# A change to a kernel

A Trainium2 kernel in raw Bass. Each change is traced through the code before it is run; then its result is given, and at the end why.

## The inputs

From the reference program:

~~~python
kernel_name = 'mk_hybrid_d1_jaxref_r8_8fa387'
~~~

The reference program's inputs, by name, type and shape:

~~~text
L0_attn_a_x: float32 [32, 256, 128]
L0_attn_a_Wq: float32 [128, 128]
L0_attn_a_bq: float32 [128]
L0_attn_a_Wk: float32 [128, 128]
L0_attn_a_bk: float32 [128]
L0_attn_a_Wv: float32 [128, 128]
L0_attn_a_bv: float32 [128]
L0_attn_a_Wa: float32 [128, 1]
L0_attn_a_ba: float32 [1]
L0_attn_a_Wb: float32 [128, 1]
L0_attn_a_bb: float32 [1]
L0_attn_a_Wg: float32 [128, 128]
L0_attn_a_bg: float32 [128]
L0_attn_a_Wo: float32 [128, 128]
L0_attn_a_bo: float32 [128]
L0_attn_b_W_in: float32 [128, 772]
L0_attn_b_conv_w: float32 [512, 4]
L0_attn_b_conv_b: float32 [512]
L0_attn_b_dt_bias: float32 [4]
L0_attn_b_A_log: float32 [4]
L0_attn_b_D: float32 [4]
L0_attn_b_norm_w: float32 [256]
L0_attn_b_W_out: float32 [256, 128]
L0_ffn_w_gate: int32 [384, 128]
L0_ffn_w_up: int32 [384, 128]
L0_ffn_w_down: int32 [128, 384]
~~~

## The kernel

This version passes the check below. Parts that the changes do not touch are left out, as marked.

~~~python
import concourse.bass as bass
from concourse import mybir
from contextlib import ExitStack
BATCH, SEQ, DIM = 32, 256, 128
HIDDEN = 384
HEADS, HEAD_DIM, STATE = 4, 64, 128
INNER = HEADS * HEAD_DIM
TAPS = 4
CHUNK = 32
PROJ = 2 * INNER + 2 * STATE + HEADS
P = 128
TILES = BATCH * SEQ // P
GROUP_TILES = 4
GROUP = GROUP_TILES * P
STREAMS = 2
PAIRS = TILES // (GROUP_TILES * STREAMS)
PAIR_COLS = STREAMS * GROUP
BATCHES = GROUP // SEQ
TRI = SEQ + P
LEVELS = 7
FF_BLOCKS = HIDDEN // P
CONV_BLOCKS = (INNER + 2 * STATE) // P
INNER_BLOCKS = INNER // P
PHASES = 4
LN_EPS = 1e-5
RMS_EPS = 1e-5
DEQUANT = 1.0 / 127.0
def constants():
    import numpy as np
    r, c = np.arange(P)[:, None], np.arange(P)[None, :]
    eye = (r == c).astype(np.float32)
    parts = [eye, np.zeros((P, P), np.float32)]
    for level in range(LEVELS):
        n = 2 ** level
        below = (r // (2 * n) == c // (2 * n)) & (r % (2 * n) >= n) & (c % (2 * n) < n)
        parts.append(eye - below.astype(np.float32))
    parts.append(np.broadcast_to((c % CHUNK != 0).astype(np.float32), (P, P)))
    return np.ascontiguousarray(np.concatenate(parts, axis=1))
def build(nc, x_in, Wq, bq, Wk, bk, Wv, bv, Wa, ba, Wb, bb, Wg, bg, Wo, bo,
          W_in, conv_w, conv_b, dt_bias, A_log, D_skip, norm_w, W_out,
          w_gate, w_up, w_down, tables, out):
    f32, i32 = mybir.dt.float32, mybir.dt.int32
    ALU, ACT, AX = mybir.AluOpType, mybir.ActivationFunctionType, mybir.AxisListType
    ds = bass.ds
    ctx = ExitStack()
    with ctx:
        def sb(name, shape, dt=f32):
            return ctx.enter_context(nc.sbuf_tensor(name, shape, dt))
        def sem(name):
            return ctx.enter_context(nc.semaphore(name))
        def upto(n, u):
            return STREAMS * n + u + 1
        paced = []
        def pace(name):
            paced.append(sem(name))
            return paced[-1]
        x_all = sb("x_all", [P, TILES * DIM])
        tab = sb("tab", [P, (3 + LEVELS) * P])
        ident, eye_zero = tab[:, 0:P], tab[:, 0:2 * P]
# ... lines 60 to 79 left out
        aexp_row = sb("aexp_row", [P, HEADS])
        aneg_row = sb("aneg_row", [P, HEADS])
        ff_int = sb("ff_int", [P, 3, HIDDEN], i32)
        ff_raw = sb("ff_raw", [P, 3, HIDDEN])
        gateT, upT = sb("gateT", [P, HIDDEN]), sb("upT", [P, HIDDEN])
        downT = sb("downT", [P, FF_BLOCKS, DIM])
        U = range(STREAMS)
        stats = [sb(f"stats{u}", [P, GROUP_TILES, 6]) for u in U]
        mv = [sb(f"mv{u}", [P, GROUP_TILES, 2]) for u in U]
        carrier = [sb(f"carrier{u}", [P, 1]) for u in U]
        var_eps = [sb(f"var_eps{u}", [P, GROUP_TILES]) for u in U]
        rstd = [sb(f"rstd{u}", [P, GROUP_TILES]) for u in U]
        xn = [sb(f"xn{u}", [P, GROUP]) for u in U]
        xnT = [sb(f"xnT{u}", [P, GROUP]) for u in U]
        ff = [sb(f"ff{u}", [P, 2 * FF_BLOCKS, GROUP]) for u in U]
        silu_g = [ff[u][:, 0:FF_BLOCKS, :] for u in U]
        hidT = [ff[u][:, FF_BLOCKS:, :] for u in U]
        assert LEVELS - 1 == 2 * FF_BLOCKS
        Wlev = [None] + [[ff[u][:, k, :] for u in U] for k in range(LEVELS - 1)]
        ARENA = 20 * GROUP + 64
        arena = [sb(f"arena{u}", [P, ARENA]) for u in U]
        def carver():
            at = [0]
            def carve(cols):
                a, at[0] = at[0], at[0] + cols
                assert at[0] <= ARENA, at[0]
                return [arena[u][:, a:a + cols] for u in U]
            return carve
# ... lines 108 to 125 left out
        DT = GROUP_TILES * HEADS
        ROWS = STREAMS * DT
# ... lines 128 to 130 left out
        z_dt, nabs_dt, e_dt, den_dt, rec_dt, w_dt, w2_dt, acc_dt, relu_dt, dt_dt, dA_dt, decay = small
        decay1 = sb("decay1", [P, DT])
        bank = [[ctx.enter_context(nc.psum_tensor(f"bank{u}_{k}", [P, GROUP], f32)) for k in range(4)]
                for u in U]
        first_x_in, second_x_in, rest_x_in, x_out = (sem(n) for n in ("first_x_in", "second_x_in", "rest_x_in", "x_out"))
        tables_in, attn_in, later_in = sem("tables_in"), sem("attn_in"), sem("later_in")
        consts_set, ff_float, ffT_mm, ffT_done, aexp_done, prep_done = (
            sem("consts_set"), sem("ff_float"), sem("ffT_mm"), sem("ffT_done"), sem("aexp_done"), sem("prep_done"))
        stats_done, mv_done, var_done, rstd_done, xn_done, tr_done, xnT_done, x_done = (
            pace(n) for n in ("stats_done", "mv_done", "var_done", "rstd_done", "xn_done", "tr_done", "xnT_done", "x_done"))
        gate_mm, up_mm, down_mm, silu_done, hid_done = (
            pace(n) for n in ("gate_mm", "up_mm", "down_mm", "silu_done", "hid_done"))
        k_mm, v_mm, ab_mm, q_mm, g_mm, kT_mm, abc_mm, G_mm, w0_mm, corr_mm, WT_mm, PT_mm, OT_mm, y_mm = (
            pace(n) for n in ("k_mm", "v_mm", "ab_mm", "q_mm", "g_mm", "kT_mm", "abc_mm", "G_mm",
                              "w0_mm", "corr_mm", "WT_mm", "PT_mm", "OT_mm", "y_mm"))
        kb_done, v_done, ablog_done, ab_done, q_done, g_done, ksq_done, kss_done, kmax_done, kinv_done, kn_done, kT_done = (
            pace(n) for n in ("kb_done", "v_done", "ablog_done", "ab_done", "q_done", "g_done", "ksq_done", "kss_done",
                              "kmax_done", "kinv_done", "kn_done", "kT_done"))
        gam_done, LTraw_done, LT_done, w0_done, v1_done, WT_done, PT_done, og_done, xb_done = (
            pace(n) for n in ("gam_done", "LTraw_done", "LT_done", "w0_done", "v1_done",
                              "WT_done", "PT_done", "og_done", "xb_done"))
        ms_mm, out_mm, ms_done, rms_done = (pace(n) for n in ("ms_mm", "out_mm", "ms_done", "rms_done"))
        Z_mm, T_mm, R_mm, W_done, T_done, R_done = ([sem(f"{n}{u}") for u in U] for n in
                                                    ("Z_mm", "T_mm", "R_mm", "W_done", "T_done", "R_done"))
        conv_mm, z_mm, xtok_mm, cb_mm, habc_mm, hy_mm = ([sem(f"{n}{u}") for u in U] for n in (
            "conv_mm", "z_mm", "xtok_mm", "cb_mm", "habc_mm", "hy_mm"))
        conv_init, tap_done, xbc_done, sz_done, xt_done, cb_done = ([sem(f"{n}{u}") for u in U] for n in (
            "conv_init", "tap_done", "xbc_done", "sz_done", "xt_done", "cb_done"))
        hgam_done, score_done, ydt_done, yT_done, ysq_done = ([sem(f"{n}{u}") for u in U] for n in (
            "hgam_done", "score_done", "ydt_done", "yT_done", "ysq_done"))
        per_stream = (Z_mm, T_mm, R_mm, W_done, T_done, R_done, conv_mm, z_mm, xtok_mm, cb_mm, habc_mm, hy_mm, conv_init,
                      tap_done, xbc_done, sz_done, xt_done, cb_done, hgam_done, score_done, ydt_done, yT_done, ysq_done)
        W_set, dt_step = [sem(f"W_set{u}") for u in U], sem("dt_step")
        per_pair = dt_mm, e_done, decay_done, decay1_done, dAT_mm, back_mm = [
            sem(n) for n in ("dt_mm", "e_done", "decay_done", "decay1_done", "dAT_mm", "back_mm")]
        ATTN_DMAS = 14
        LATER_DMAS = 8 + CONV_BLOCKS + INNER_BLOCKS + HEADS
        def tile4(ap):
            return ap.rearrange("p (t c) -> p t c", t=GROUP_TILES)
        def cols(k):
            return slice(k * P, (k + 1) * P)
        def strip(b, c):
            a = b * TRI + c * SEQ
            return slice(a, a + SEQ - c * P)
        def diag(t):
            a = (t // 2) * TRI + (t % 2) * SEQ
            return slice(a, a + P)
        def halves(ap, level, which):
            return ap.rearrange("p (q s n) -> p q s n", s=2, n=2 ** level)[:, :, which, :]
        def packed(ap, level):
            return ap.rearrange("p (q n) -> p q n", n=2 ** level)
        def half_cols(t):
            return slice(t * P // 2, (t + 1) * P // 2)
        def nth(n):
            return n + 1
        def taps_upto(i, r, s):
            return TAPS_ALL * i + 2 * (TAPS - 1) * (r // 2) + 2 * (s - 1) + r % 2 + 1
        def group_cols(pair, u):
            return ds(pair * PAIR_COLS + u * GROUP, GROUP)
        SERIES = [1.0 / n for n in range(13, 2, -2)]
        TAPS_ALL = (TAPS - 1) * CONV_BLOCKS
        DT_STEPS = 2 + 6 + len(SERIES) + 3
        CS_STEPS = 3
        def dt_steps(i, n):
            return (DT_STEPS + CS_STEPS) * i + n
        block = ctx.enter_context(nc.Block())
        @block.sync
        def _(sp):
# ... lines 199 to 204 left out
            sp.dma_start(tab[:, :], tables).then_inc(tables_in, 16)
            def load(dst, src, loaded):
                sp.dma_start(dst, src).then_inc(loaded, 16)
            def column(v):
                return v.rearrange("(p a) -> p a", a=1)
            def row(v):
                return v.rearrange("(a n) -> a n", a=1).partition_broadcast(P)[:, 0, :]
# ... lines 212 to 250 left out
        def _(pool):
# ... lines 252 to 256 left out
            def ln_rstd(k, u):
                pool.wait_ge(mv_done, upto(k + 1, u))
                nc.gpsimd.tensor_tensor(var_eps[u][:, :], mv[u][:, :, 1], eps_cols[:, :], ALU.add).then_inc(var_done, 1)
                pool.wait_ge(var_done, upto(k + 1, u))
                nc.gpsimd.tensor_tensor(rstd[u][:, :], var_eps[u][:, :], half_neg[:, :], ALU.pow).then_inc(rstd_done, 1)
            def attention_half(u, iu, v, ib, jf):
                if ib is not None:
                    pool.wait_ge(rest_x_in, 16 * (PAIRS - 2))
                    pool.wait_ge(second_x_in, 16)
                    pool.wait_ge(first_x_in, 16 * STREAMS)
                    pool.wait_ge(xb_done, upto(ib, v))
                    pool.wait_ge(x_done, upto(ib, v))
                    nc.gpsimd.tensor_tensor(tile4(xb[v]), tile4(x_all[:, group_cols(ib, v)]),
                                            bo_row[:, :].unsqueeze(1).broadcast_to([P, GROUP_TILES, P]),
                                            ALU.add).then_inc(xb_done, 1)
                if iu is not None:
                    ln_rstd(iu + 1, u)
                if jf is not None:
                    pool.wait_ge(kmax_done, upto(jf + 1, v))
                    nc.gpsimd.tensor_tensor(kinv[v], kss[v], half_neg[:, :], ALU.pow).then_inc(kinv_done, 1)
                    pool.wait_ge(consts_set, 4)
                    pool.wait_ge(LTraw_done, upto(jf + 1, v))
                    for b in range(BATCHES):
                        square = LT[v][:, b * TRI:(b + 1) * TRI].rearrange("p (s c) -> p s c", c=P)[:, 0:3:2, :]
                        last = nc.gpsimd.affine_select(out=square, in_=square, compare_op=ALU.not_equal, fill=1.0, base=0,
                                                       pattern=[[0, 2], [-1, P]], channel_multiplier=1)
                    last.then_inc(LT_done, 1)
            for u in U:
                ln_rstd(0, u)
            pool.wait_ge(attn_in, 16 * ATTN_DMAS)
            attention_half(None, None, 0, None, 0)
            attention_half(0, 0, 1, None, 0)
            with pool.Fori(0, PAIRS - 1) as i:
                attention_half(1, i, 0, i, i + 1)
                attention_half(0, i + 1, 1, i, i + 1)
            attention_half(1, PAIRS - 1, 0, PAIRS - 1, None)
            attention_half(None, None, 1, PAIRS - 1, None)
            with pool.Fori(0, PAIRS) as i:
                for u in U:
                    ln_rstd(PAIRS + i + 1, u)
            def space_half(u, iu, v, jf):
                if u is not None:
                    for h in range(HEADS):
                        pool.wait_ge(hgam_done[u], nth(HEADS * iu + h + 1))
                        pool.wait_ge(cb_done[u], nth(BATCHES * (iu + 1)))
                        pool.wait_ge(hy_mm[u], nth(HEADS * iu + (h - 1 if h >= 2 else 0)))
                        nc.gpsimd.tensor_tensor(score[h % 2][u], cb[u], hgam[h % 2][u], ALU.mult).then_inc(score_done[u], 1)
                    for r in range(INNER_BLOCKS):
                        pool.wait_ge(ydt_done[u], nth(INNER_BLOCKS * iu + r + 1))
                        pool.wait_ge(sz_done[u], nth(INNER_BLOCKS * (iu + 1)))
                        nc.gpsimd.tensor_tensor(yT[r][u], yT[r][u], siluz[r][u], ALU.mult).then_inc(yT_done[u], 1)
                if v is not None:
                    ln_rstd(2 * PAIRS + jf + 1, v)
                if u is not None:
                    pool.wait_ge(ms_done, upto(iu + 1, u))
                    nc.gpsimd.tensor_tensor(rms[u], ms[u], half_neg[:, :], ALU.pow).then_inc(rms_done, 1)
            space_half(None, None, 0, 0)
            space_half(0, 0, 1, 0)
            with pool.Fori(0, PAIRS - 1) as i:
                space_half(1, i, 0, i + 1)
                space_half(0, i + 1, 1, i + 1)
            space_half(1, PAIRS - 1, None, None)
            with pool.Fori(0, PAIRS) as i:
                for u in U:
                    ln_rstd(3 * PAIRS + i + 1, u)
        @block.scalar
        def _(act):
            def feature_major(k, u, src):
                act.wait_ge(tr_done, upto(k + 1, u))
                nc.scalar.activation(xnT[u][:, :], bank[u][src][:, :], ACT.Copy).then_inc(xnT_done, 1)
            def T_out(u, i, level):
                act.wait_ge(T_mm[u], nth((LEVELS - 2) * i + level))
                nc.scalar.activation(halves(Tm[u], level, 0), packed(bank[u][2][:, 0:GROUP // 2], level),
                                     ACT.Copy).then_inc(T_done[u], 1)
            def R_out(u, i, level):
                act.wait_ge(R_mm[u], nth(LEVELS * i + level + 1))
                if level == 0:
                    nc.scalar.activation(Rm[u], bank[u][0][:, :], ACT.Copy).then_inc(R_done[u], 1)
                elif level < LEVELS - 1:
                    nc.scalar.activation(halves(Rm[u], level, 1), halves(bank[u][0][:, :], level, 1),
                                         ACT.Copy).then_inc(R_done[u], 1)
                else:
                    nc.scalar.activation(halves(Rm[u], level, 1), packed(bank[u][0][:, 0:GROUP // 2], level),
                                         ACT.Copy).then_inc(R_done[u], 1)
            def attention_half(u, iu, v, ib, jf):
                inverse, end, begin = iu is not None, ib is not None, jf is not None
                if end:
                    act.wait_ge(w0_mm, upto(ib + 1, v))
                    nc.scalar.activation(w0tok[v], bank[v][3][:, 0:BATCHES * P], ACT.Copy).then_inc(w0_done, 1)
                if inverse:
                    R_out(u, iu, 0)
                if end:
                    act.wait_ge(WT_mm, upto(ib + 1, v))
                    nc.scalar.activation(WT[v], bank[v][1][:, :], ACT.Copy).then_inc(WT_done, 1)
                if inverse:
                    T_out(u, iu, 1)
                if end:
                    feature_major(ib + 1, v, 2)
                if inverse:
                    R_out(u, iu, 1)
                    T_out(u, iu, 2)
                if begin:
                    act.wait_ge(ablog_done, upto(jf + 1, v))
                    act.wait_ge(PT_done, upto(jf, v))
                    nc.scalar.activation(ab[v], ablog[v], ACT.Sigmoid).then_inc(ab_done, 1)
                if inverse:
                    R_out(u, iu, 2)
                if begin:
                    act.wait_ge(kb_done, upto(jf + 1, v))
                    nc.scalar.activation(ksq[v], kb[v], ACT.Square).then_inc(ksq_done, 1)
                if inverse:
                    T_out(u, iu, 3)
                if begin:
                    act.wait_ge(q_mm, upto(jf + 1, v))
                    act.wait_ge(PT_mm, upto(jf, v))
                    nc.scalar.activation(qT[v], bank[v][3][:, :], ACT.Identity, bias=bq_col[:, :]).then_inc(q_done, 1)
                if inverse:
                    R_out(u, iu, 3)
                if begin:
                    act.wait_ge(kT_mm, upto(jf + 1, v))
                    nc.scalar.activation(kT[v], bank[v][1][:, :], ACT.Copy).then_inc(kT_done, 1)
                if inverse:
                    T_out(u, iu, 4)
                    R_out(u, iu, 4)
                if begin:
                    act.wait_ge(g_mm, upto(jf + 1, v))
                    act.wait_ge(og_done, upto(jf, v))
                    nc.scalar.activation(gT[v], bank[v][1][:, :], ACT.Sigmoid, bias=bg_col[:, :]).then_inc(g_done, 1)
                if inverse:
                    T_out(u, iu, 5)
                    R_out(u, iu, 5)
                    R_out(u, iu, 6)
            act.wait_ge(tables_in, 16)
            nc.scalar.activation(ff[0][:, :, :].rearrange("p k (t c) -> p (k t) c", c=P),
                                 ident.unsqueeze(1).broadcast_to([P, 2 * FF_BLOCKS * GROUP_TILES, P]),
                                 ACT.Copy).then_inc(W_set[0], 1)
            for u in U:
                feature_major(0, u, 3)
# ... lines 395 to 398 left out
                attention_half(1, i, 0, i, i + 1)
                attention_half(0, i + 1, 1, i, i + 1)
            attention_half(1, PAIRS - 1, 0, PAIRS - 1, None)
            for n, dst in enumerate((gateT[:, :], upT[:, :], downT[:, :, :].rearrange("p k d -> p (k d)"))):
                act.wait_ge(ffT_mm, n + 1)
                nc.scalar.activation(dst, bank[0][1 + n][:, 0:HIDDEN], ACT.Copy).then_inc(ffT_done, 1)
            attention_half(None, None, 1, PAIRS - 1, None)
            def ffn(run):
                with act.Fori(0, PAIRS) as i:
                    n = FF_BLOCKS * (i + PAIRS * run)
                    for j in range(FF_BLOCKS):
                        for u in U:
                            act.wait_ge(gate_mm, upto(n + j + 1, u))
                            act.wait_ge(hid_done, upto(n, u))
                            nc.scalar.activation(silu_g[u][:, j, :], bank[u][(1, 3, 1)[j]][:, :], ACT.Silu,
                                                 scale=DEQUANT).then_inc(silu_done, 1)
                    for u in U:
                        act.wait_ge(up_mm, upto(n + FF_BLOCKS, u))
                    for u in U:
                        feature_major((2 * run + 1) * PAIRS + i + 1, u, 0)
            act.wait_ge(later_in, 16 * LATER_DMAS)
            nc.scalar.activation(aexp_row[:, :], alog_row[:, :], ACT.Exp).then_inc(aexp_done, 1)
            ffn(0)
            def space_half(u, iu, v, jf):
                end, begin = u is not None, v is not None
                def first_tap(r):
                    act.wait_ge(conv_mm[v], nth(CONV_BLOCKS * jf + r + 1))
                    act.wait_ge(ydt_done[v], nth(INNER_BLOCKS * jf))
                    nc.scalar.activation(xbc[r][v], bank[v][(0, 3, 1, 0)[r]][:, :], ACT.Identity,
                                         scale=convw_sb[:, r, TAPS - 1:TAPS],
                                         bias=convb_sb[:, r:r + 1]).then_inc(conv_init[v], 1)
                def silu_x(r):
                    act.wait_ge(tap_done[v], nth(taps_upto(jf, r, TAPS - 1)))
                    nc.scalar.activation(xbc[r][v], xbc[r][v], ACT.Silu).then_inc(xbc_done[v], 1)
                def silu_z(r):
                    act.wait_ge(z_mm[v], nth(INNER_BLOCKS * jf + r + 1))
                    act.wait_ge(yT_done[v], nth(INNER_BLOCKS * jf))
                    nc.scalar.activation(siluz[r][v], bank[v][(3, 1)[r]][:, :], ACT.Silu).then_inc(sz_done[v], 1)
                def square_y(r):
                    act.wait_ge(yT_done[u], nth(INNER_BLOCKS * iu + r + 1))
                    act.wait_ge(out_mm, upto(iu, u))
                    nc.scalar.activation(ysq[r][u], yT[r][u], ACT.Square).then_inc(ysq_done[u], 1)
                if begin and v == 0:
                    act.wait_ge(dt_step, dt_steps(jf, 2))
                    nc.scalar.activation(e_dt[:, :], nabs_dt[:, :], ACT.Exp).then_inc(e_done, 1)
                if begin:
                    first_tap(0)
                    first_tap(1)
                    first_tap(2)
                if begin and v == 0:
                    act.wait_ge(back_mm, nth(jf + 1))
                    act.wait_ge(habc_mm[0], nth(HEADS * jf))
                    act.wait_ge(decay1_done, nth(jf))
                    nc.scalar.activation(decay[:, :], bank[0][2][:, 0:ROWS], ACT.Exp).then_inc(decay_done, 1)
                elif begin:
                    act.wait_ge(decay_done, nth(jf + 1))
                    act.wait_ge(habc_mm[v], nth(HEADS * jf))
                    nc.scalar.activation(decay1[:, :], decay[:, DT:2 * DT], ACT.Copy).then_inc(decay1_done, 1)
                if begin:
                    silu_x(0)
                if end:
                    square_y(0)
                if begin:
                    silu_x(1)
                    first_tap(3)
                    silu_z(0)
                if end:
                    square_y(1)
                if begin:
                    silu_x(2)
                    silu_x(3)
                    silu_z(1)
                    feature_major(2 * PAIRS + jf + 1, v, 0)
                    for b in range(BATCHES):
                        act.wait_ge(cb_mm[v], nth(BATCHES * jf + b + 1))
                        act.wait_ge(score_done[v], nth(HEADS * jf))
                        nc.scalar.activation(cb[v][:, b * TRI:(b + 1) * TRI], bank[v][1 + b][:, 0:TRI],
                                             ACT.Copy).then_inc(cb_done[v], 1)
# ... lines 477 to 484 left out
        def _(dve):
            def stats_of(k, u, pair):
                if not isinstance(k, int) or k >= PAIRS:
                    dve.wait_ge(x_done, upto(k - 1, u))
                for t in range(GROUP_TILES):
                    last = nc.vector.bn_stats(stats[u][:, t, :], x_all[:, ds(pair * PAIR_COLS + u * GROUP + t * P, P)])
                last.then_inc(stats_done, 1)
                dve.wait_ge(stats_done, upto(k + 1, u))
                nc.vector.memset(carrier[u][:, :], 0.0)
                for t in range(GROUP_TILES):
                    last = nc.vector.bn_aggr(mv[u][:, t, :], stats[u][:, t, :])
                last.then_inc(mv_done, 1)
            def normalise(k, u, pair):
                dve.wait_ge(rstd_done, upto(k + 1, u))
                dve.wait_ge(tr_done, upto(k, u))
                for t in range(GROUP_TILES):
                    last = nc.vector.tensor_scalar(xn[u][:, cols(t)],
                                                   x_all[:, ds(pair * PAIR_COLS + u * GROUP + t * P, P)],
                                                   mv[u][:, t, 0:1], rstd[u][:, t:t + 1], ALU.subtract, ALU.mult)
                last.then_inc(xn_done, 1)
# ... lines 505 to 514 left out
            def per_tile(ap):
                return ap.unsqueeze(1).broadcast_to([P, GROUP_TILES, ap.shape[-1]])
# ... lines 517 to 536 left out
            def attention_half(u, iu, v, ib, jf):
# ... lines 538 to 603 left out
                if end:
                    dve.wait_ge(y_mm, upto(ib + 1, v))
                    dve.wait_ge(xb_done, upto(ib + 1, v))
                    nc.vector.tensor_tensor(x_all[:, group_cols(ib, v)], bank[v][0][:, :], xb[v],
                                            ALU.add).then_inc(x_done, 1)
            attention_half(None, None, 0, None, 0)
            dve.wait_ge(W_set[0], 1)
# ... lines 611 to 616 left out
                attention_half(0, i + 1, 1, i, i + 1)
            dve.wait_ge(later_in, 16 * LATER_DMAS)
            nc.vector.tensor_copy(ff_raw[:, :, :], ff_int[:, :, :]).then_inc(ff_float, 1)
            for k in range(INNER_BLOCKS):
                nc.vector.tensor_scalar(wout_sb[:, k, :], wout_raw[:, k, :], normw_col[:, k:k + 1], None,
                                        ALU.mult).then_inc(prep_done, 1)
            attention_half(1, PAIRS - 1, 0, PAIRS - 1, None)
            attention_half(None, None, 1, PAIRS - 1, None)
            def ffn(run):
                phase = 2 * run + 1
                with dve.Fori(0, PAIRS) as i:
                    nxt = (i + 1) % PAIRS
                    it = phase * PAIRS + i
                    n = FF_BLOCKS * (i + PAIRS * run)
                    for j in range(FF_BLOCKS):
                        for u in U:
                            dve.wait_ge(silu_done, upto(n + j + 1, u))
                            dve.wait_ge(up_mm, upto(n + j + 1, u))
                            dve.wait_ge(down_mm, upto(i + PAIRS * run, u))
                            nc.vector.scalar_tensor_tensor(hidT[u][:, j, :], bank[u][(2, 0, 2)[j]][:, :], DEQUANT,
                                                           silu_g[u][:, j, :], ALU.mult, ALU.mult).then_inc(hid_done, 1)
                        if j == 0:
                            for u in U:
                                stats_of(it + 1, u, nxt)
                        if j == 1:
                            for u in U:
                                normalise(it + 1, u, nxt)
                    for u in U:
                        dve.wait_ge(down_mm, upto(i + PAIRS * run + 1, u))
                        nc.vector.scalar_tensor_tensor(x_all[:, group_cols(i, u)], bank[u][3][:, :], DEQUANT,
                                                       x_all[:, group_cols(i, u)], ALU.mult, ALU.add).then_inc(x_done, 1)
            dve.wait_ge(aexp_done, 1)
            nc.vector.tensor_scalar(aneg_row[:, :], aexp_row[:, :], -1.0, None, ALU.mult).then_inc(prep_done, 1)
            ffn(0)
            def space_half(u, iu, v, jf):
                end, begin, pair_dt = u is not None, v is not None, v == 0
                taken = [0]
                def step(ins):
                    taken[0] += 1
                    ins.then_inc(dt_step, 1)
                def prior():
                    dve.wait_ge(dt_step, dt_steps(jf, taken[0]))
                def taps(s, *blocks):
                    for q in blocks:
                        if s == 1:
                            dve.wait_ge(conv_init[v], nth(CONV_BLOCKS * jf + q + 1))
                        else:
                            dve.wait_ge(tap_done[v], nth(taps_upto(jf, q, s - 1)))
                        src = bank[v][(0, 3, 1, 0)[q]][:, :].rearrange("p (b t) -> p b t", t=SEQ)[:, :, 0:SEQ - s]
                        acc = xbc[q][v].rearrange("p (b t) -> p b t", t=SEQ)[:, :, s:SEQ]
                        nc.vector.scalar_tensor_tensor(acc, src, convw_sb[:, q, TAPS - 1 - s:TAPS - s], acc,
                                                       ALU.mult, ALU.add).then_inc(tap_done[v], 1)
                def head_decay(h):
                    dve.wait_ge(habc_mm[u], nth(HEADS * iu + h + 1))
                    dve.wait_ge(score_done[u], nth(HEADS * iu + (h - 1 if h >= 2 else 0)))
                    for b in range(BATCHES):
                        for c in range(2):
# ... lines 674 to 792 left out
        def _(pe):
            mm = nc.tensor.matmul
            def transposes(k, u, dst):
                pe.wait_ge(xn_done, upto(k + 1, u))
                for t in range(GROUP_TILES):
                    last = nc.tensor.transpose(bank[u][dst][:, cols(t)], xn[u][:, cols(t)], ident)
                last.then_inc(tr_done, 1)
# ... lines 800 to 845 left out
            def attention_half(u, iu, v, ib, jf):
# ... lines 847 to 946 left out
                if begin:
                    mm(bank[v][1][:, :], wg_sb[:, :], xnT[v][:, :], start=True, stop=True).then_inc(g_mm, 1)
                if inverse:
                    T_of(u, iu, 5)
# ... lines 951 to 969 left out
            attention_half(1, PAIRS - 1, 0, PAIRS - 1, None)
            pe.wait_ge(ff_float, 1)
            for n in range(3):
                for k in range(FF_BLOCKS):
                    last = nc.tensor.transpose(bank[0][1 + n][:, cols(k)], ff_raw[:, n, cols(k)], ident)
                last.then_inc(ffT_mm, 1)
            attention_half(None, None, 1, PAIRS - 1, None)
            def ffn(run):
                phase = 2 * run + 1
                for u in U:
                    pe.wait_ge(x_done, upto(phase * PAIRS, u))
                with pe.Fori(0, PAIRS) as i:
                    it = phase * PAIRS + i
                    n = FF_BLOCKS * (i + PAIRS * run)
                    for j in range(FF_BLOCKS):
                        for u in U:
                            if j == 0:
                                pe.wait_ge(xnT_done, upto(it + 1, u))
                                pe.wait_ge(silu_done, upto(n, u))
                            elif j == 1:
                                pe.wait_ge(x_done, upto(it, u))
                            else:
                                pe.wait_ge(silu_done, upto(n + 1, u))
                            mm(bank[u][(1, 3, 1)[j]][:, :], gateT[:, cols(j)], xnT[u][:, :],
                               start=True, stop=True).then_inc(gate_mm, 1)
                            if j == 0:
                                pe.wait_ge(hid_done, upto(n, u))
                            elif j == 2:
                                pe.wait_ge(hid_done, upto(n + 1, u))
                            mm(bank[u][(2, 0, 2)[j]][:, :], upT[:, cols(j)], xnT[u][:, :],
                               start=True, stop=True).then_inc(up_mm, 1)
                    for u in U:
                        pe.wait_ge(hid_done, upto(n + 2, u))
                    for u in U:
                        transposes(it + 1, u, 0)
                    for u in U:
                        pe.wait_ge(hid_done, upto(n + FF_BLOCKS, u))
                        for t in range(GROUP_TILES):
                            for j in range(FF_BLOCKS):
                                last = mm(bank[u][3][:, cols(t)], hidT[u][:, j, cols(t)], downT[:, j, :],
                                          start=(j == 0), stop=(j == FF_BLOCKS - 1))
                        last.then_inc(down_mm, 1)
            pe.wait_ge(ffT_done, 3)
            pe.wait_ge(consts_set, 4)
            pe.wait_ge(later_in, 16 * LATER_DMAS)
            ffn(0)
            for u in U:
                pe.wait_ge(x_done, upto(2 * PAIRS, u))
            pe.wait_ge(prep_done, INNER_BLOCKS + 1)
            def space_half(u, iu, v, jf):
                end, begin, pair_dt = u is not None, v is not None, v == 0
                def conv(r):
                    mm(bank[v][(0, 3, 1, 0)[r]][:, :], win_sb[:, INNER + r * P:INNER + (r + 1) * P], xnT[v][:, :],
                       start=True, stop=True).then_inc(conv_mm[v], 1)
                def gate(r):
                    pe.wait_ge(tap_done[v], nth(taps_upto(jf, 1 + r, TAPS - 1)))
                    mm(bank[v][(3, 1)[r]][:, :], win_sb[:, cols(r)], xnT[v][:, :], start=True, stop=True).then_inc(z_mm[v], 1)
                def token_major(r):
                    pe.wait_ge(xbc_done[v], nth(CONV_BLOCKS * jf + r + 1))
# ... lines 1029 to 1034 left out
                    for t in range(GROUP_TILES):
                        last = nc.tensor.transpose(bank[v][(2, 3)[r]][:, cols(t)], xbc[r][v][:, cols(t)], ident)
                    last.then_inc(xtok_mm[v], 1)
                def spread_decay(w, it, h):
                    if w == 0:
                        pe.wait_ge(decay_done, nth(it + 1))
                    else:
                        pe.wait_ge(decay1_done, nth(it + 1))
# ... lines 1043 to 1140 left out
_INS = ['L0_attn_a_x', 'L0_attn_a_Wq', 'L0_attn_a_bq', 'L0_attn_a_Wk', 'L0_attn_a_bk', 'L0_attn_a_Wv', 'L0_attn_a_bv',
# ... lines 1142 to 1144 left out
def kernel(**inputs):
# ... lines 1146 to 1151 left out
    for name in _INS:
        a = _np.ascontiguousarray(inputs[name])
        arrays[f"in_{name}"] = a
        args.append(nc.dram_tensor(f"in_{name}", a.shape, _mybir.dt.from_np(a.dtype), kind="ExternalInput").ap())
    table = constants()
    arrays["in_tables"] = table
    args.append(nc.dram_tensor("in_tables", table.shape, _mybir.dt.float32, kind="ExternalInput").ap())
    out = nc.dram_tensor("out", (BATCH, SEQ, DIM), _mybir.dt.float32, kind="ExternalOutput").ap()
# ... lines 1160 to 1163 left out
~~~

## The check

Each version is built for the chip and then run in the instruction-level simulator with its race detector on. The run must end, and the outputs must be finite and agree with the reference within bounds. A version can fail by a data race, a semaphore race, a deadlock, NaN or inf, wrong values, a read of memory that it has not written, or a refusal by the build. The simulator fills memory that was never written with NaN and refuses most reads of bytes that still belong to an earlier tile. The race detector takes semaphore waits and drains, with what follows from them, as order. Queue order serves between TensorE's matmuls and transposes, except in the row-tile case below; on another engine it does not order a compute instruction's write after an earlier compute instruction's read, whatever the distance. It also counts as data races, when nothing orders them, two engines on one PSUM bank and 32-partition quadrant, reads included; two matmuls from different row tiles of one tiling mode into one bank and quadrant; and two Pool instructions in which different Q7 cores both read or both write the same 16 partitions, the cores being counted from each operand's start partition. A wait on an engine's compute instruction covers its earlier compute instructions. Most reads of SBUF or PSUM bytes last written under another tensor's name are refused, padding included.

## Change 1, to the kernel above

~~~diff
--- before.py
+++ after.py
@@ -25,6 +25,7 @@
 LN_EPS = 1e-5
 RMS_EPS = 1e-5
 DEQUANT = 1.0 / 127.0
+NARROW = 128.0
 def constants():
     import numpy as np
     r, c = np.arange(P)[:, None], np.arange(P)[None, :]
@@ -39,7 +40,7 @@
 def build(nc, x_in, Wq, bq, Wk, bk, Wv, bv, Wa, ba, Wb, bb, Wg, bg, Wo, bo,
           W_in, conv_w, conv_b, dt_bias, A_log, D_skip, norm_w, W_out,
           w_gate, w_up, w_down, tables, out):
-    f32, i32 = mybir.dt.float32, mybir.dt.int32
+    f32, f16, i32 = mybir.dt.float32, mybir.dt.float16, mybir.dt.int32
     ALU, ACT, AX = mybir.AluOpType, mybir.ActivationFunctionType, mybir.AxisListType
     ds = bass.ds
     ctx = ExitStack()
@@ -83,6 +84,10 @@
         ff_raw = sb("ff_raw", [P, 3, HIDDEN])
         gateT, upT = sb("gateT", [P, HIDDEN]), sb("upT", [P, HIDDEN])
         downT = sb("downT", [P, FF_BLOCKS, DIM])
+        gate16, up16 = sb("gate16", [P, HIDDEN], f16), sb("up16", [P, HIDDEN], f16)
+        down16 = sb("down16", [P, FF_BLOCKS, DIM], f16)
+        wmax, wmin, widest, widest_all = (sb(n, [P, 1]) for n in ("wmax", "wmin", "widest", "widest_all"))
+        narrow = sb("narrow", [P, 1], i32)
         U = range(STREAMS)
         stats = [sb(f"stats{u}", [P, GROUP_TILES, 6]) for u in U]
         mv = [sb(f"mv{u}", [P, GROUP_TILES, 2]) for u in U]
@@ -93,6 +98,8 @@
         xnT = [sb(f"xnT{u}", [P, GROUP]) for u in U]
         ff = [sb(f"ff{u}", [P, 2 * FF_BLOCKS, GROUP]) for u in U]
         silu_g = [ff[u][:, 0:FF_BLOCKS, :] for u in U]
+        xh, xl = ([sb(f"{n}{u}", [P, GROUP], f16) for u in U] for n in ("xh", "xl"))
+        hh, hl = ([sb(f"{n}{u}", [P, FF_BLOCKS, GROUP], f16) for u in U] for n in ("hh", "hl"))
         hidT = [ff[u][:, FF_BLOCKS:, :] for u in U]
         assert LEVELS - 1 == 2 * FF_BLOCKS
         Wlev = [None] + [[ff[u][:, k, :] for u in U] for k in range(LEVELS - 1)]
@@ -134,12 +141,12 @@
                 for u in U]
         first_x_in, second_x_in, rest_x_in, x_out = (sem(n) for n in ("first_x_in", "second_x_in", "rest_x_in", "x_out"))
         tables_in, attn_in, later_in = sem("tables_in"), sem("attn_in"), sem("later_in")
+        widest_step, widest_mm, narrow_set = sem("widest_step"), sem("widest_mm"), sem("narrow_set")
         consts_set, ff_float, ffT_mm, ffT_done, aexp_done, prep_done = (
             sem("consts_set"), sem("ff_float"), sem("ffT_mm"), sem("ffT_done"), sem("aexp_done"), sem("prep_done"))
         stats_done, mv_done, var_done, rstd_done, xn_done, tr_done, xnT_done, x_done = (
             pace(n) for n in ("stats_done", "mv_done", "var_done", "rstd_done", "xn_done", "tr_done", "xnT_done", "x_done"))
-        gate_mm, up_mm, down_mm, silu_done, hid_done = (
-            pace(n) for n in ("gate_mm", "up_mm", "down_mm", "silu_done", "hid_done"))
+        down_mm, xh_done, xl_done = (pace(n) for n in ("down_mm", "xh_done", "xl_done"))
         k_mm, v_mm, ab_mm, q_mm, g_mm, kT_mm, abc_mm, G_mm, w0_mm, corr_mm, WT_mm, PT_mm, OT_mm, y_mm = (
             pace(n) for n in ("k_mm", "v_mm", "ab_mm", "q_mm", "g_mm", "kT_mm", "abc_mm", "G_mm",
                               "w0_mm", "corr_mm", "WT_mm", "PT_mm", "OT_mm", "y_mm"))
@@ -152,13 +159,15 @@
         ms_mm, out_mm, ms_done, rms_done = (pace(n) for n in ("ms_mm", "out_mm", "ms_done", "rms_done"))
         Z_mm, T_mm, R_mm, W_done, T_done, R_done = ([sem(f"{n}{u}") for u in U] for n in
                                                     ("Z_mm", "T_mm", "R_mm", "W_done", "T_done", "R_done"))
+        gate_mm, up_mm, silu_done, hid_done, hh_done, hl_done = ([sem(f"{n}{u}") for u in U] for n in (
+            "gate_mm", "up_mm", "silu_done", "hid_done", "hh_done", "hl_done"))
         conv_mm, z_mm, xtok_mm, cb_mm, habc_mm, hy_mm = ([sem(f"{n}{u}") for u in U] for n in (
             "conv_mm", "z_mm", "xtok_mm", "cb_mm", "habc_mm", "hy_mm"))
         conv_init, tap_done, xbc_done, sz_done, xt_done, cb_done = ([sem(f"{n}{u}") for u in U] for n in (
             "conv_init", "tap_done", "xbc_done", "sz_done", "xt_done", "cb_done"))
         hgam_done, score_done, ydt_done, yT_done, ysq_done = ([sem(f"{n}{u}") for u in U] for n in (
             "hgam_done", "score_done", "ydt_done", "yT_done", "ysq_done"))
-        per_stream = (Z_mm, T_mm, R_mm, W_done, T_done, R_done, conv_mm, z_mm, xtok_mm, cb_mm, habc_mm, hy_mm, conv_init,
+        per_stream = (gate_mm, up_mm, silu_done, hid_done, hh_done, hl_done, Z_mm, T_mm, R_mm, W_done, T_done, R_done, conv_mm, z_mm, xtok_mm, cb_mm, habc_mm, hy_mm, conv_init,
                       tap_done, xbc_done, sz_done, xt_done, cb_done, hgam_done, score_done, ydt_done, yT_done, ysq_done)
         W_set, dt_step = [sem(f"W_set{u}") for u in U], sem("dt_step")
         per_pair = dt_mm, e_done, decay_done, decay1_done, dAT_mm, back_mm = [
@@ -185,6 +194,8 @@
             return n + 1
         def taps_upto(i, r, s):
             return TAPS_ALL * i + 2 * (TAPS - 1) * (r // 2) + 2 * (s - 1) + r % 2 + 1
+        def x_parts(run, i, u):
+            return upto(run * (PAIRS + 1) + i + 1, u)
         def group_cols(pair, u):
             return ds(pair * PAIR_COLS + u * GROUP, GROUP)
         SERIES = [1.0 / n for n in range(13, 2, -2)]
@@ -291,9 +302,20 @@
                 attention_half(0, i + 1, 1, i, i + 1)
             attention_half(1, PAIRS - 1, 0, PAIRS - 1, None)
             attention_half(None, None, 1, PAIRS - 1, None)
-            with pool.Fori(0, PAIRS) as i:
-                for u in U:
-                    ln_rstd(PAIRS + i + 1, u)
+            def ffn(run):
+                def ffn_half(u, i, prev):
+                    n = FF_BLOCKS * (i + PAIRS * run)
+                    ln_rstd((2 * run + 1) * PAIRS + i + 1, u)
+                    for j in range(FF_BLOCKS):
+                        pool.wait_ge(hh_done[u], nth(n + j + 1))
+                        nc.gpsimd.tensor_tensor(hl[u][:, j, :], hidT[u][:, j, :], hh[u][:, j, :],
+                                                ALU.subtract).then_inc(hl_done[u], 1)
+                ffn_half(0, 0, None)
+                ffn_half(1, 0, 0)
+                with pool.Fori(0, PAIRS - 1) as i:
+                    ffn_half(0, i + 1, i)
+                    ffn_half(1, i + 1, i + 1)
+            ffn(0)
             def space_half(u, iu, v, jf):
                 if u is not None:
                     for h in range(HEADS):
@@ -316,9 +338,7 @@
                 space_half(1, i, 0, i + 1)
                 space_half(0, i + 1, 1, i + 1)
             space_half(1, PAIRS - 1, None, None)
-            with pool.Fori(0, PAIRS) as i:
-                for u in U:
-                    ln_rstd(3 * PAIRS + i + 1, u)
+            ffn(1)
         @block.scalar
         def _(act):
             def feature_major(k, u, src):
@@ -402,20 +422,41 @@
             for n, dst in enumerate((gateT[:, :], upT[:, :], downT[:, :, :].rearrange("p k d -> p (k d)"))):
                 act.wait_ge(ffT_mm, n + 1)
                 nc.scalar.activation(dst, bank[0][1 + n][:, 0:HIDDEN], ACT.Copy).then_inc(ffT_done, 1)
+            for n, dst in enumerate((gate16[:, :], up16[:, :], down16[:, :, :].rearrange("p k d -> p (k d)"))):
+                nc.scalar.activation(dst, bank[0][1 + n][:, 0:HIDDEN], ACT.Copy).then_inc(ffT_done, 1)
             attention_half(None, None, 1, PAIRS - 1, None)
             def ffn(run):
-                with act.Fori(0, PAIRS) as i:
+                def high_x(k, i, u):
+                    act.wait_ge(xnT_done, upto(k + 1, u))
+                    nc.scalar.activation(xh[u][:, :], xnT[u][:, :], ACT.Copy).then_inc(xh_done, 1)
+                def ffn_half(u, i, prev):
+                    k = (2 * run + 1) * PAIRS + i + 1
                     n = FF_BLOCKS * (i + PAIRS * run)
-                    for j in range(FF_BLOCKS):
-                        for u in U:
-                            act.wait_ge(gate_mm, upto(n + j + 1, u))
-                            act.wait_ge(hid_done, upto(n, u))
-                            nc.scalar.activation(silu_g[u][:, j, :], bank[u][(1, 3, 1)[j]][:, :], ACT.Silu,
-                                                 scale=DEQUANT).then_inc(silu_done, 1)
-                    for u in U:
-                        act.wait_ge(up_mm, upto(n + FF_BLOCKS, u))
-                    for u in U:
-                        feature_major((2 * run + 1) * PAIRS + i + 1, u, 0)
+                    def gate(j):
+                        act.wait_ge(gate_mm[u], nth(n + j + 1))
+                        act.wait_ge(hid_done[u], nth(n))
+                        nc.scalar.activation(silu_g[u][:, j, :], bank[u][(1, 3, 1)[j]][:, :], ACT.Silu,
+                                             scale=DEQUANT).then_inc(silu_done[u], 1)
+                    def high_part(j):
+                        act.wait_ge(hid_done[u], nth(n + j + 1))
+                        act.wait_ge(down_mm, upto(i + PAIRS * run, u))
+                        nc.scalar.activation(hh[u][:, j, :], hidT[u][:, j, :], ACT.Copy).then_inc(hh_done[u], 1)
+                    gate(0)
+                    gate(1)
+                    high_part(0)
+                    gate(2)
+                    high_part(1)
+                    act.wait_ge(up_mm[u], nth(n + FF_BLOCKS))
+                    feature_major(k, u, 0)
+                    high_x(k, i + 1, u)
+                    high_part(2)
+                for u in U:
+                    high_x((2 * run + 1) * PAIRS, 0, u)
+                ffn_half(0, 0, None)
+                ffn_half(1, 0, 0)
+                with act.Fori(0, PAIRS - 1) as i:
+                    ffn_half(0, i + 1, i)
+                    ffn_half(1, i + 1, i + 1)
             act.wait_ge(later_in, 16 * LATER_DMAS)
             nc.scalar.activation(aexp_row[:, :], alog_row[:, :], ACT.Exp).then_inc(aexp_done, 1)
             ffn(0)
@@ -620,31 +661,53 @@
             for k in range(INNER_BLOCKS):
                 nc.vector.tensor_scalar(wout_sb[:, k, :], wout_raw[:, k, :], normw_col[:, k:k + 1], None,
                                         ALU.mult).then_inc(prep_done, 1)
+            dve.wait_ge(ff_float, 1)
+            all_weights = ff_raw[:, :, :].rearrange("p k h -> p (k h)")
+            nc.vector.tensor_reduce(wmax[:, :], all_weights, AX.X, ALU.max).then_inc(widest_step, 1)
+            nc.vector.tensor_reduce(wmin[:, :], all_weights, AX.X, ALU.min).then_inc(widest_step, 1)
+            dve.wait_ge(widest_step, 2)
+            nc.vector.scalar_tensor_tensor(widest[:, :], wmin[:, :], -1.0, wmax[:, :], ALU.mult, ALU.max).then_inc(widest_step, 1)
             attention_half(1, PAIRS - 1, 0, PAIRS - 1, None)
+            dve.wait_ge(widest_mm, 1)
+            nc.vector.tensor_reduce(widest_all[:, :], bank[0][0][:, 0:P], AX.X, ALU.max).then_inc(widest_step, 1)
+            dve.wait_ge(widest_step, 4)
+            nc.vector.tensor_scalar(narrow[:, :], widest_all[:, :], NARROW, None, ALU.is_le).then_inc(narrow_set, 1)
             attention_half(None, None, 1, PAIRS - 1, None)
             def ffn(run):
                 phase = 2 * run + 1
-                with dve.Fori(0, PAIRS) as i:
+                def low_x(i, u):
+                    dve.wait_ge(xh_done, x_parts(run, i, u))
+                    nc.vector.tensor_tensor(xl[u][:, :], xnT[u][:, :], xh[u][:, :], ALU.subtract).then_inc(xl_done, 1)
+                def add_residual(u, i):
+                    dve.wait_ge(down_mm, upto(i + PAIRS * run + 1, u))
+                    nc.vector.scalar_tensor_tensor(x_all[:, group_cols(i, u)], bank[u][3][:, :], DEQUANT,
+                                                   x_all[:, group_cols(i, u)], ALU.mult, ALU.add).then_inc(x_done, 1)
+                def ffn_half(u, i, prev):
                     nxt = (i + 1) % PAIRS
-                    it = phase * PAIRS + i
+                    k = phase * PAIRS + i + 1
                     n = FF_BLOCKS * (i + PAIRS * run)
-                    for j in range(FF_BLOCKS):
-                        for u in U:
-                            dve.wait_ge(silu_done, upto(n + j + 1, u))
-                            dve.wait_ge(up_mm, upto(n + j + 1, u))
-                            dve.wait_ge(down_mm, upto(i + PAIRS * run, u))
-                            nc.vector.scalar_tensor_tensor(hidT[u][:, j, :], bank[u][(2, 0, 2)[j]][:, :], DEQUANT,
-                                                           silu_g[u][:, j, :], ALU.mult, ALU.mult).then_inc(hid_done, 1)
-                        if j == 0:
-                            for u in U:
-                                stats_of(it + 1, u, nxt)
-                        if j == 1:
-                            for u in U:
-                                normalise(it + 1, u, nxt)
-                    for u in U:
-                        dve.wait_ge(down_mm, upto(i + PAIRS * run + 1, u))
-                        nc.vector.scalar_tensor_tensor(x_all[:, group_cols(i, u)], bank[u][3][:, :], DEQUANT,
-                                                       x_all[:, group_cols(i, u)], ALU.mult, ALU.add).then_inc(x_done, 1)
+                    def hidden(j):
+                        dve.wait_ge(silu_done[u], nth(n + j + 1))
+                        dve.wait_ge(up_mm[u], nth(n + j + 1))
+                        dve.wait_ge(down_mm, upto(i + PAIRS * run, u))
+                        nc.vector.scalar_tensor_tensor(hidT[u][:, j, :], bank[u][(2, 0, 2)[j]][:, :], DEQUANT,
+                                                       silu_g[u][:, j, :], ALU.mult, ALU.mult).then_inc(hid_done[u], 1)
+                    stats_of(k, u, nxt)
+                    hidden(0)
+                    hidden(1)
+                    normalise(k, u, nxt)
+                    hidden(2)
+                    if prev is not None:
+                        add_residual(1 - u, prev)
+                    low_x(i + 1, u)
+                for u in U:
+                    low_x(0, u)
+                ffn_half(0, 0, None)
+                ffn_half(1, 0, 0)
+                with dve.Fori(0, PAIRS - 1) as i:
+                    ffn_half(0, i + 1, i)
+                    ffn_half(1, i + 1, i + 1)
+                add_residual(1, PAIRS - 1)
             dve.wait_ge(aexp_done, 1)
             nc.vector.tensor_scalar(aneg_row[:, :], aexp_row[:, :], -1.0, None, ALU.mult).then_inc(prep_done, 1)
             ffn(0)
@@ -973,43 +1036,65 @@
                 for k in range(FF_BLOCKS):
                     last = nc.tensor.transpose(bank[0][1 + n][:, cols(k)], ff_raw[:, n, cols(k)], ident)
                 last.then_inc(ffT_mm, 1)
+            pe.wait_ge(widest_step, 3)
+            pe.wait_ge(x_done, upto(PAIRS, 0))
+            nc.tensor.transpose(bank[0][0][:, 0:P], widest[:, 0:1].broadcast_to([P, P]), ident).then_inc(widest_mm, 1)
             attention_half(None, None, 1, PAIRS - 1, None)
-            def ffn(run):
+            def ffn_of(run, exact16):
                 phase = 2 * run + 1
-                for u in U:
-                    pe.wait_ge(x_done, upto(phase * PAIRS, u))
-                with pe.Fori(0, PAIRS) as i:
+                def gate_up(u, i):
                     it = phase * PAIRS + i
                     n = FF_BLOCKS * (i + PAIRS * run)
+                    def project(to, wide, narrow16, j):
+                        if exact16:
+                            mm(to, narrow16[:, cols(j)], xh[u][:, :], start=True, stop=False)
+                            return mm(to, narrow16[:, cols(j)], xl[u][:, :], start=False, stop=True)
+                        return mm(to, wide[:, cols(j)], xnT[u][:, :], start=True, stop=True)
+                    pe.wait_ge(xl_done, x_parts(run, i, u))
                     for j in range(FF_BLOCKS):
-                        for u in U:
-                            if j == 0:
-                                pe.wait_ge(xnT_done, upto(it + 1, u))
-                                pe.wait_ge(silu_done, upto(n, u))
-                            elif j == 1:
-                                pe.wait_ge(x_done, upto(it, u))
+                        if j == 0:
+                            pe.wait_ge(silu_done[u], nth(n))
+                            pe.wait_ge(hid_done[u], nth(n))
+                        elif j == 1:
+                            pe.wait_ge(x_done, upto(it, u))
+                        else:
+                            pe.wait_ge(silu_done[u], nth(n + 1))
+                            pe.wait_ge(hid_done[u], nth(n + 1))
+                        project(bank[u][(1, 3, 1)[j]][:, :], gateT, gate16, j).then_inc(gate_mm[u], 1)
+                        project(bank[u][(2, 0, 2)[j]][:, :], upT, up16, j).then_inc(up_mm[u], 1)
+                def down(u, i):
+                    pe.wait_ge(hl_done[u], nth(FF_BLOCKS * (i + PAIRS * run + 1)))
+                    for t in range(GROUP_TILES):
+                        to = bank[u][3][:, cols(t)]
+                        for j in range(FF_BLOCKS):
+                            if exact16:
+                                mm(to, hh[u][:, j, cols(t)], down16[:, j, :], start=(j == 0), stop=False)
+                                last = mm(to, hl[u][:, j, cols(t)], down16[:, j, :], start=False, stop=(j == FF_BLOCKS - 1))
                             else:
-                                pe.wait_ge(silu_done, upto(n + 1, u))
-                            mm(bank[u][(1, 3, 1)[j]][:, :], gateT[:, cols(j)], xnT[u][:, :],
-                               start=True, stop=True).then_inc(gate_mm, 1)
-                            if j == 0:
-                                pe.wait_ge(hid_done, upto(n, u))
-                            elif j == 2:
-                                pe.wait_ge(hid_done, upto(n + 1, u))
-                            mm(bank[u][(2, 0, 2)[j]][:, :], upT[:, cols(j)], xnT[u][:, :],
-                               start=True, stop=True).then_inc(up_mm, 1)
-                    for u in U:
-                        pe.wait_ge(hid_done, upto(n + 2, u))
-                    for u in U:
-                        transposes(it + 1, u, 0)
-                    for u in U:
-                        pe.wait_ge(hid_done, upto(n + FF_BLOCKS, u))
-                        for t in range(GROUP_TILES):
-                            for j in range(FF_BLOCKS):
-                                last = mm(bank[u][3][:, cols(t)], hidT[u][:, j, cols(t)], downT[:, j, :],
-                                          start=(j == 0), stop=(j == FF_BLOCKS - 1))
-                        last.then_inc(down_mm, 1)
-            pe.wait_ge(ffT_done, 3)
+                                last = mm(to, hidT[u][:, j, cols(t)], downT[:, j, :], start=(j == 0), stop=(j == FF_BLOCKS - 1))
+                    last.then_inc(down_mm, 1)
+                def ffn_half(u, i, prev):
+                    gate_up(u, i)
+                    if prev is not None:
+                        down(1 - u, prev)
+                    pe.wait_ge(hid_done[u], nth(FF_BLOCKS * (i + PAIRS * run) + 2))
+                    transposes(phase * PAIRS + i + 1, u, 0)
+                ffn_half(0, 0, None)
+                ffn_half(1, 0, 0)
+                with pe.Fori(0, PAIRS - 1) as i:
+                    ffn_half(0, i + 1, i)
+                    ffn_half(1, i + 1, i + 1)
+                down(1, PAIRS - 1)
+            def ffn(run):
+                for u in U:
+                    pe.wait_ge(x_done, upto((2 * run + 1) * PAIRS, u))
+                fits = pe.value_load(narrow[0:1, 0:1], min_val=0, max_val=1)
+                with pe.If(fits > 0):
+                    ffn_of(run, True)
+                with pe.Else():
+                    ffn_of(run, False)
+            pe.wait_ge(narrow_set, 1)
+            pe.wait_ge(ffT_done, 6)
             pe.wait_ge(consts_set, 4)
             pe.wait_ge(later_in, 16 * LATER_DMAS)
             ffn(0)
~~~

### Trace

1. The diff, hunk by hunk.
 - New constants: `NARROW = 128.0` and dtype `f16`.
 - New SBUF: `gate16`, `up16`, `down16`, four `[P,1]` statistics, `narrow` (i32), `xh`, `xl`, `hh`, `hl` per stream.
 - Semaphores: `widest_step`, `widest_mm`, `narrow_set`, paced `xh_done` and `xl_done`. `gate_mm`, `up_mm`, `silu_done`, `hid_done` move from paced to `per_stream`, with `hh_done`, `hl_done` added. Helper `x_parts`.
 - Pool: `ffn(run)` with `ln_rstd` and `hl = hidT - hh`.
 - ACT: three more copies out of `bank[0][1..3]`, and an `ffn` split by stream with `high_x`, `high_part`.
 - DVE: max/min of weights, `narrow`, `low_x`, delayed `add_residual`.
 - PE: transpose of `widest` into `bank[0][0]`, split fp16 or fp32 matmuls under `pe.If`, staggered `down`.

2. Space. Printed buffers: x_all 32768, tab 5120, ff_int, ff_raw and the three transposed weights 13824, xn and xnT 8192, ff 24576, arenas 82432. New: 2304 + 4096 + 12288 + 20 = 18708. The sum is 185620 bytes against about 212992 usable. The rest is partly left out, so no total can be formed, but 27 KB remains. PSUM still has eight banks. Semaphores count to about 133.

3. Semaphore bases. `upto(0,u)` is u+1 and `nth(0)` is 1, so paced names begin at 2 and per-stream names at 1; the initialisation is left out. `gate_mm` and its companions were removed from `pace` and added to the `per_stream` tuple, so each is listed once and all their waits now use `nth`.

4. Are the new fp16 weights read safely? The ACT loop has already waited `ffT_mm` 3. PE waits `ffT_done` 6 before rewriting `bank[0][1..3]`; in between it runs a half with stream 1's banks. 3 + 3 increments equal 6.

5. Widest. DVE waits `ff_float`, increments `widest_step` to 2, waits 2, then increments to 3. PE waits 3 and `x_done` `upto(8,0)` = 17, which is stream 0's last residual read of `bank[0][0]`. The transpose puts all 128 partition maxima in each row. DVE waits `widest_mm`, reduces (4), waits 4 and writes `narrow`. PE waits `narrow_set` 1 before both the `value_load` and any FFN write to `bank[0][0]`. DVE incremented 3 before its own half, so no circle. The broadcast input only repeats along the free dimension. The argument order of `tensor_reduce` and the behaviour of `pe.If`/`pe.Else` have no printed counterpart and stay open.

6. Arithmetic. Integers up to 128 in magnitude are exact in fp16; otherwise the fp32 branch runs. High plus residual fp16 keeps about 22 bits. Accumulation: `start=True, stop=False` then `start=False` on one bank. In `down`, each tile's start clears the bank's bits, not data, as the Trainium skill's PSUM page states; earlier tiles' groups are closed, so their sums survive. The values are sound.

7. `xh`, `xl`, `xnT` counts. Each run makes 1 + 8 = 9 parts per stream; `x_parts(1,0,0)` = `upto(10,0)` = 21, and after run 0 the value is 2 + 18 = 20, so it is the next increment. Can ACT overwrite `xnT` while DVE subtracts? `feature_major` follows `up_mm[u]` at `nth(n+3)`; PE waited `xl_done` before those matmuls, so both DVE's read and ACT's own earlier read lie behind it. The last parts of run 0 (i+1 = 8) are followed in the space phase by ACT waits on `tap_done`, which cover DVE's earlier `low_x`.

8. `hh`, `hl`, `hidT`. `high_part` and `hidden` both wait `down_mm` `upto(i+8*run,u)`. PE's `down` waits `hl_done` at 3(i+8*run+1)+1, in both branches, so Pool's and ACT's reads precede it. Pool writes `hl` only after `hh_done`, itself after that down. Closed.

9. PE order. Trips: gate_up(0,0), transposes; gate_up(1,0), down(0,0), transposes; loop first: gate_up(0,1), down(1,0), gate_up(1,1), down(0,1). The end adds down(1,7). The increments alternate 0,1, as the paced `down_mm` needs. `x_done` follows: (0,0), (1,0), (0,1), up to (1,7).

10. PSUM banks. Block 0 uses banks 1 and 2, guarded by `silu_done` and `hid_done` at `nth(n)`. Block 1 uses 3 and 0: bank 3 by `x_done upto(it,u)` (previous residual), bank 0 by `xl_done`, which follows ACT's `feature_major`. Block 2 reuses 1 and 2 behind `nth(n+1)`. Transposes into bank 0 wait `nth(n+2)`. `down` into bank 3 follows hid 3, hence silu 2. Each write has its reader's wait.

11. DVE reordering. `stats_of` now opens the half. Could `bn_aggr` overwrite `mv[u]` while the earlier `normalise` still reads it? Between them DVE ran `low_x(i+1,u)`, whose `xh_done` follows ACT's `feature_major`, `tr_done`, PE's transposes and `xn_done`. On the first trip `low_x(0,u)` gives the same chain. `rstd` and `var_eps` follow through `mv_done`. The same chain orders the in-place residual after `normalise` read that group. At i = 7 the statistics read pair 0, whose residual was issued long before and is behind `upto(k-1,u)`.

12. Deadlock, middle trip i = 3. PE gate_up(1,3) block 1 needs residual (1,2), issued by DVE at the end of half (0,3). That needs down(1,2), which PE issued in half (0,3). DVE's normalise(0) needs Pool's rstd, after Pool's `hl` for (1,2), which needs ACT `high_part(2)` of (1,2); that needs PE's transposes of half (1,2), and these need down(0,2), whose hl came from Pool's previous half. Each link points backwards. Last: down(1,7) then `add_residual(1,7)`. First: `down_mm` `upto(0,u)` is met by the initial count.

13. Operands. Pool touches only SBUF; fp16 is written to SBUF alone; both matmul operands are fp16 or both fp32; all start at partition 0. `narrow` is i32 and written before the load. Lines for the space halves, PE's `ffn(1)` call and output DMAs are left out; the counts handed to them are unchanged.

14. Weighing. No fault follows from the printed lines. The riskiest new access is `bn_aggr` into `mv[u]` ahead of `hidden(0)`, closed by `dve.wait_ge(xh_done, x_parts(run, i, u))` in `low_x`. The remaining doubt is the builder's treatment of the PE branch and unseen space. The forecast is that this version should pass.

Verdict before the run: it passes the check (chance of passing: 80 in 100).

### Result

The version passed the check.

## Why change 1 passed

A near version failed with a data race:

~~~text
PsumBankConflict: PSUM bank conflict (core 0): Activation READ(bank0_1) and the earlier PE WRITE(bank0_1) both use PSUM bank 1, partitions 0-31, and nothing orders them: the earlier instruction is PE instruction #2010 and engine Activation is only synchronized with PE instructions through #2003.
Prior Instruction I-3914 :  PE Matmult wait:S[widest_step]>=3 out=[dt.float32@bank0_1_set+384:[[512, 128], [1, 128]]] in=[dt.float32@tab_set:[[1280, 128], [1, 128]], dt.float32@widest_set:[[1, 128], [0, 128]]] start_tensor_calc=True stop_tensor_calc=True is_transpose=True tile_size=(128, 128) tile_position=(0, 0)  update:S[widest_mm]++1
[cut]
~~~

From that version to this one:

~~~diff
--- before.py
+++ after.py
@@ -670,5 +670,5 @@
             attention_half(1, PAIRS - 1, 0, PAIRS - 1, None)
             dve.wait_ge(widest_mm, 1)
-            nc.vector.tensor_reduce(widest_all[:, :], bank[0][1][:, HIDDEN:HIDDEN + P], AX.X, ALU.max).then_inc(widest_step, 1)
+            nc.vector.tensor_reduce(widest_all[:, :], bank[0][0][:, 0:P], AX.X, ALU.max).then_inc(widest_step, 1)
             dve.wait_ge(widest_step, 4)
             nc.vector.tensor_scalar(narrow[:, :], widest_all[:, :], NARROW, None, ALU.is_le).then_inc(narrow_set, 1)
@@ -1038,5 +1038,6 @@
                 last.then_inc(ffT_mm, 1)
             pe.wait_ge(widest_step, 3)
-            nc.tensor.transpose(bank[0][1][:, HIDDEN:HIDDEN + P], widest[:, 0:1].broadcast_to([P, P]), ident).then_inc(widest_mm, 1)
+            pe.wait_ge(x_done, upto(PAIRS, 0))
+            nc.tensor.transpose(bank[0][0][:, 0:P], widest[:, 0:1].broadcast_to([P, P]), ident).then_inc(widest_mm, 1)
             attention_half(None, None, 1, PAIRS - 1, None)
             def ffn_of(run, exact16):
~~~

The easiest place to break was the new transpose of `widest`. It writes PSUM while ACT is copying the transposed weights out of `bank[0][1]` to `bank[0][3]`.

This version writes `bank[0][0][:, 0:P]` after `pe.wait_ge(x_done, upto(PAIRS, 0))`. That is count 17: a base of 2 plus 15 increments, the last being DVE's final residual read of `bank[0][0]` for stream 0. The three weight copies and their fp16 twins read other banks. DVE reduces only after `widest_mm`, and PE waits `narrow_set` before any feed-forward write.

The near version put the transpose in `bank[0][1][:, HIDDEN:HIDDEN + P]`, columns 384 to 511. These are disjoint from the copied 0 to 383 but lie in the same bank. ACT's `ffT_mm` waits cover only the weight transposes, so nothing orders its reads with PE #2010. The message says ACT is synchronised with PE only through #2003. If the numbers run on, that is the third transpose, so the reader is likely the `gateT` copy.

The deciding rule is that two engines on one bank and 32-partition quadrant conflict whatever the columns. It comes from the message and the check's text, and the Trainium skill's PSUM page gives the same collision for the chip.

The trace in hindsight. The forecast was right. Step 5 decided it: it names `bank[0][0]`, recounts `upto(8,0)` as 17, and puts PE's write after the residual read. It does not say why bank 1 would fail, and step 14 calls `bn_aggr` the riskiest access instead.



Recounted: 18708 new bytes, 185620 bytes for the buffers that step 2 lists, 133 semaphores, `x_parts(1,0,0)` at 21 against 20 after run 0.

The simulator pass settles there the doubts about `tensor_reduce` arguments, space, the left-out initialisation and whether `pe.If` and `pe.Else` build; a run executes only the branch that `narrow` selects, so the other branch rests on the trace, and on a chip none of this is run. Step 3 (semaphore base), step 4 (PE's half on stream 1's banks) and step 13 (unprinted calls) rested on left-out lines.

To carry over. When a change adds a PE write into spare columns of a PSUM bank, check every other engine's accesses to that whole bank and quadrant, reads and writes, and that each of them is ordered with the write.
